# Down projection lags one tile further: four-deep hidden-tile buffers, the finish steps moved one slot later, and the transposed output staged in the residual buffer

A Trainium2 kernel in raw Bass, reviewed for correctness before it was run.

## The reference

~~~python
import numpy as np
import jax
import jax.numpy as jnp
def _softmax(x, axis=-1):
    return jax.nn.softmax(x, axis=axis)
def _gelu(x):
    return jax.nn.gelu(x, approximate=True)
def _silu(x):
    return jax.nn.silu(x)
def _sigmoid(x):
    return jax.nn.sigmoid(x)
def _layernorm(x, axis=-1, eps=1e-05):
    m = jnp.mean(x, axis=axis, keepdims=True)
    v = jnp.var(x, axis=axis, keepdims=True)
    return (x - m) / jnp.sqrt(v + eps)
def _scatter_add(tgt, idx, src, axis=0):
    return tgt.at[idx].add(src)
def _segment_sum(src, seg, n):
    return jax.ops.segment_sum(src, seg, n)
kernel_name = 'mk_seq_postln_d1_jaxref_r8_9f4dc8'
def setup_inputs(seed: int=0):
    np.random.seed(seed)
    _w = jnp.asarray
    def _L0_attn_setup():
        import jax, jax.numpy as jnp
        import numpy as np
        HID = 128
        NH = 4
        HD = HID // NH
        KS = 4
        C = 64
        EPS = 1e-05
        B = 4
        L = 512
        def _causal_dwconv(x, w):
            xc = jnp.moveaxis(x, 1, 2)
            y = jax.lax.conv_general_dilated(xc, w, window_strides=(1,), padding=[(w.shape[-1] - 1, 0)], dimension_numbers=('NCH', 'OIH', 'NCH'), feature_group_count=w.shape[0])
            return jnp.moveaxis(jax.nn.silu(y), 1, 2)
        def _forward(x, Wq, Wk, Wv, Wb, conv_q, conv_k, conv_v, g, Wo):
            Bx, Lx, _ = x.shape
            N = Lx // C
            q = _causal_dwconv(x @ Wq, conv_q).reshape(Bx, Lx, NH, HD)
            k = _causal_dwconv(x @ Wk, conv_k).reshape(Bx, Lx, NH, HD)
            v = _causal_dwconv(x @ Wv, conv_v).reshape(Bx, Lx, NH, HD)
            q = q / jnp.linalg.norm(q, axis=-1, keepdims=True)
            k = k / jnp.linalg.norm(k, axis=-1, keepdims=True)
            beta = jax.nn.sigmoid(x @ Wb)
            Q = q.reshape(Bx, N, C, NH, HD)
            K = k.reshape(Bx, N, C, NH, HD)
            V = v.reshape(Bx, N, C, NH, HD)
            bta = beta.reshape(Bx, N, C, NH, 1)
            Kb = K * bta
            Vb = V * bta
            A = jnp.einsum('bnihd,bnjhd->bnij', Kb, K)
            T0 = jnp.eye(C, dtype=x.dtype) - jnp.tril(A, -1)
            col = jnp.arange(C)
            def body(i, T):
                row = jax.lax.dynamic_slice_in_dim(T, i, 1, axis=2)[:, :, 0]
                acc = jnp.einsum('bnj,bnjc->bnc', row, T)
                new_row = jnp.where(col < i, row + acc, row)
                return jax.lax.dynamic_update_slice_in_dim(T, new_row[:, :, None, :], i, axis=2)
            T = jax.lax.fori_loop(1, C, body, T0)
            W = jnp.einsum('bnij,bnjhd->bnihd', T, Kb)
            U = jnp.einsum('bnij,bnjhd->bnihd', T, Vb)
            def chunk_step(S, inp):
                q_i, k_i, w_i, u0 = inp
                Sd = jnp.diagonal(S, axis1=-2, axis2=-1)
                u_i = u0 - w_i * Sd[:, None]
                o_inter = q_i * Sd[:, None]
                A_i = jnp.tril(jnp.einsum('bchd,bchd->bc', q_i, k_i))
                o_intra = A_i[:, :, None, None] * u_i
                S = S + jnp.einsum('bchd,bche->bhde', k_i, u_i)
                return (S, o_inter + o_intra)
            xs = tuple((jnp.moveaxis(a, 1, 0) for a in (Q, K, W, U)))
            S0 = jnp.zeros((Bx, NH, HD, HD), x.dtype)
            S, O = jax.lax.scan(chunk_step, S0, xs)
            o = jnp.moveaxis(O, 0, 1).reshape(Bx, Lx, NH, HD)
            o = o * jax.lax.rsqrt(jnp.mean(o * o, axis=-1, keepdims=True) + EPS) * g
            out = o.reshape(Bx, Lx, NH * HD) @ Wo
            return (out, S)
        def _reference_tuple_inner(x, Wq, Wk, Wv, Wb, conv_q, conv_k, conv_v, g, Wo):
            return _forward(x, Wq, Wk, Wv, Wb, conv_q, conv_k, conv_v, g, Wo)
        key = jax.random.key(seed)
        ks = jax.random.split(key, 9)
        return {'x': jax.random.normal(ks[0], (B, L, HID), jnp.float32), 'Wq': jax.random.normal(ks[1], (HID, HID), jnp.float32) * 0.02, 'Wk': jax.random.normal(ks[2], (HID, HID), jnp.float32) * 0.02, 'Wv': jax.random.normal(ks[3], (HID, HID), jnp.float32) * 0.02, 'Wb': jax.random.normal(ks[4], (HID, NH), jnp.float32) * 0.02, 'conv_q': jax.random.normal(ks[5], (HID, 1, KS), jnp.float32) * 0.5, 'conv_k': jax.random.normal(ks[6], (HID, 1, KS), jnp.float32) * 0.5, 'conv_v': jax.random.normal(ks[7], (HID, 1, KS), jnp.float32) * 0.5, 'g': jnp.ones((HD,), jnp.float32), 'Wo': jax.random.normal(ks[8], (HID, HID), jnp.float32) * 0.02}
    _L0_attn_in = _L0_attn_setup()
    def _L0_ffn_setup():
        import jax, jax.numpy as jnp
        import numpy as np
        H = 128
        I = 88
        E = 64
        TOP_K = 8
        NG = 8
        TOPK_GROUP = 4
        N_SHARED = 2
        ROUTED_SCALE = 2.5
        S_I = I * N_SHARED
        def _route(x, gate_w, gate_bias):
            T = x.shape[0]
            logits = x @ gate_w.T
            scores = jax.nn.sigmoid(logits)
            scores_for_choice = scores + gate_bias[None, :]
            grp = scores_for_choice.reshape(T, NG, E // NG)
            group_scores = jnp.sum(jax.lax.top_k(grp, 2)[0], axis=-1)
            _, gidx = jax.lax.top_k(group_scores, TOPK_GROUP)
            gmask = jnp.zeros((T, NG), dtype=scores.dtype).at[jnp.arange(T)[:, None], gidx].set(1.0)
            emask = jnp.repeat(gmask, E // NG, axis=1)
            masked = jnp.where(emask > 0, scores_for_choice, 0.0)
            _, topk_idx = jax.lax.top_k(masked, TOP_K)
            topk_w = jnp.take_along_axis(scores, topk_idx, axis=1)
            topk_w = topk_w / (jnp.sum(topk_w, axis=-1, keepdims=True) + 1e-20)
            topk_w = topk_w * ROUTED_SCALE
            rw = jnp.zeros((T, E), dtype=scores.dtype).at[jnp.arange(T)[:, None], topk_idx].add(topk_w)
            return rw
        def _mlp(x, gw, uw, dw):
            return jax.nn.silu(x @ gw.T) * (x @ uw.T) @ dw.T
        key = jax.random.key(seed)
        ks = jax.random.split(key, 10)
        sc = 0.02
        return {'hidden_states': jax.random.normal(ks[0], (1, 128, H), dtype=jnp.float32), 'gate_w': sc * jax.random.normal(ks[1], (E, H), dtype=jnp.float32), 'gate_bias': sc * jax.random.normal(ks[2], (E,), dtype=jnp.float32), 'Wg': sc * jax.random.normal(ks[3], (E, I, H), dtype=jnp.float32), 'Wu': sc * jax.random.normal(ks[4], (E, I, H), dtype=jnp.float32), 'Wd': sc * jax.random.normal(ks[5], (E, H, I), dtype=jnp.float32), 'Sg': sc * jax.random.normal(ks[6], (S_I, H), dtype=jnp.float32), 'Su': sc * jax.random.normal(ks[7], (S_I, H), dtype=jnp.float32), 'Sd': sc * jax.random.normal(ks[8], (H, S_I), dtype=jnp.float32)}
    _L0_ffn_in = _L0_ffn_setup()
    _d = {'L0_attn_x': _L0_attn_in['x'], 'L0_attn_Wq': _L0_attn_in['Wq'], 'L0_attn_Wk': _L0_attn_in['Wk'], 'L0_attn_Wv': _L0_attn_in['Wv'], 'L0_attn_Wb': _L0_attn_in['Wb'], 'L0_attn_conv_q': _L0_attn_in['conv_q'], 'L0_attn_conv_k': _L0_attn_in['conv_k'], 'L0_attn_conv_v': _L0_attn_in['conv_v'], 'L0_attn_g': _L0_attn_in['g'], 'L0_attn_Wo': _L0_attn_in['Wo'], 'L0_ffn_gate_w': _L0_ffn_in['gate_w'], 'L0_ffn_gate_bias': _L0_ffn_in['gate_bias'], 'L0_ffn_Wg': _L0_ffn_in['Wg'], 'L0_ffn_Wu': _L0_ffn_in['Wu'], 'L0_ffn_Wd': _L0_ffn_in['Wd'], 'L0_ffn_Sg': _L0_ffn_in['Sg'], 'L0_ffn_Su': _L0_ffn_in['Su'], 'L0_ffn_Sd': _L0_ffn_in['Sd']}
    _x0 = _d['L0_attn_x']
    _d['L0_attn_x'] = jax.random.normal(jax.random.fold_in(jax.random.key(seed), 1), (8, 512, 128), dtype=_x0.dtype)
    del _x0
    return _d
def reference(L0_attn_x, L0_attn_Wq, L0_attn_Wk, L0_attn_Wv, L0_attn_Wb, L0_attn_conv_q, L0_attn_conv_k, L0_attn_conv_v, L0_attn_g, L0_attn_Wo, L0_ffn_gate_w, L0_ffn_gate_bias, L0_ffn_Wg, L0_ffn_Wu, L0_ffn_Wd, L0_ffn_Sg, L0_ffn_Su, L0_ffn_Sd):
    def _L0_attn_ref(x, Wq, Wk, Wv, Wb, conv_q, conv_k, conv_v, g, Wo):
        import jax, jax.numpy as jnp
        import numpy as np
        HID = 128
        NH = 4
        HD = HID // NH
        KS = 4
        C = 64
        EPS = 1e-05
        B = 4
        L = 512
        def _causal_dwconv(x, w):
            xc = jnp.moveaxis(x, 1, 2)
            y = jax.lax.conv_general_dilated(xc, w, window_strides=(1,), padding=[(w.shape[-1] - 1, 0)], dimension_numbers=('NCH', 'OIH', 'NCH'), feature_group_count=w.shape[0])
            return jnp.moveaxis(jax.nn.silu(y), 1, 2)
        def _forward(x, Wq, Wk, Wv, Wb, conv_q, conv_k, conv_v, g, Wo):
            Bx, Lx, _ = x.shape
            N = Lx // C
            q = _causal_dwconv(x @ Wq, conv_q).reshape(Bx, Lx, NH, HD)
            k = _causal_dwconv(x @ Wk, conv_k).reshape(Bx, Lx, NH, HD)
            v = _causal_dwconv(x @ Wv, conv_v).reshape(Bx, Lx, NH, HD)
            q = q / jnp.linalg.norm(q, axis=-1, keepdims=True)
            k = k / jnp.linalg.norm(k, axis=-1, keepdims=True)
            beta = jax.nn.sigmoid(x @ Wb)
            Q = q.reshape(Bx, N, C, NH, HD)
            K = k.reshape(Bx, N, C, NH, HD)
            V = v.reshape(Bx, N, C, NH, HD)
            bta = beta.reshape(Bx, N, C, NH, 1)
            Kb = K * bta
            Vb = V * bta
            A = jnp.einsum('bnihd,bnjhd->bnij', Kb, K)
            T0 = jnp.eye(C, dtype=x.dtype) - jnp.tril(A, -1)
            col = jnp.arange(C)
            def body(i, T):
                row = jax.lax.dynamic_slice_in_dim(T, i, 1, axis=2)[:, :, 0]
                acc = jnp.einsum('bnj,bnjc->bnc', row, T)
                new_row = jnp.where(col < i, row + acc, row)
                return jax.lax.dynamic_update_slice_in_dim(T, new_row[:, :, None, :], i, axis=2)
            T = jax.lax.fori_loop(1, C, body, T0)
            W = jnp.einsum('bnij,bnjhd->bnihd', T, Kb)
            U = jnp.einsum('bnij,bnjhd->bnihd', T, Vb)
            def chunk_step(S, inp):
                q_i, k_i, w_i, u0 = inp
                Sd = jnp.diagonal(S, axis1=-2, axis2=-1)
                u_i = u0 - w_i * Sd[:, None]
                o_inter = q_i * Sd[:, None]
                A_i = jnp.tril(jnp.einsum('bchd,bchd->bc', q_i, k_i))
                o_intra = A_i[:, :, None, None] * u_i
                S = S + jnp.einsum('bchd,bche->bhde', k_i, u_i)
                return (S, o_inter + o_intra)
            xs = tuple((jnp.moveaxis(a, 1, 0) for a in (Q, K, W, U)))
            S0 = jnp.zeros((Bx, NH, HD, HD), x.dtype)
            S, O = jax.lax.scan(chunk_step, S0, xs)
            o = jnp.moveaxis(O, 0, 1).reshape(Bx, Lx, NH, HD)
            o = o * jax.lax.rsqrt(jnp.mean(o * o, axis=-1, keepdims=True) + EPS) * g
            out = o.reshape(Bx, Lx, NH * HD) @ Wo
            return (out, S)
        def _reference_tuple_inner(x, Wq, Wk, Wv, Wb, conv_q, conv_k, conv_v, g, Wo):
            return _forward(x, Wq, Wk, Wv, Wb, conv_q, conv_k, conv_v, g, Wo)
        return _reference_tuple_inner(x, Wq, Wk, Wv, Wb, conv_q, conv_k, conv_v, g, Wo)[0]
    def _L0_ffn_ref(hidden_states, gate_w, gate_bias, Wg, Wu, Wd, Sg, Su, Sd):
        import jax, jax.numpy as jnp
        import numpy as np
        H = 128
        I = 88
        E = 64
        TOP_K = 8
        NG = 8
        TOPK_GROUP = 4
        N_SHARED = 2
        ROUTED_SCALE = 2.5
        S_I = I * N_SHARED
        def _route(x, gate_w, gate_bias):
            T = x.shape[0]
            logits = x @ gate_w.T
            scores = jax.nn.sigmoid(logits)
            scores_for_choice = scores + gate_bias[None, :]
            grp = scores_for_choice.reshape(T, NG, E // NG)
            group_scores = jnp.sum(jax.lax.top_k(grp, 2)[0], axis=-1)
            _, gidx = jax.lax.top_k(group_scores, TOPK_GROUP)
            gmask = jnp.zeros((T, NG), dtype=scores.dtype).at[jnp.arange(T)[:, None], gidx].set(1.0)
            emask = jnp.repeat(gmask, E // NG, axis=1)
            masked = jnp.where(emask > 0, scores_for_choice, 0.0)
            _, topk_idx = jax.lax.top_k(masked, TOP_K)
            topk_w = jnp.take_along_axis(scores, topk_idx, axis=1)
            topk_w = topk_w / (jnp.sum(topk_w, axis=-1, keepdims=True) + 1e-20)
            topk_w = topk_w * ROUTED_SCALE
            rw = jnp.zeros((T, E), dtype=scores.dtype).at[jnp.arange(T)[:, None], topk_idx].add(topk_w)
            return rw
        def _mlp(x, gw, uw, dw):
            return jax.nn.silu(x @ gw.T) * (x @ uw.T) @ dw.T
        B, S, _ = hidden_states.shape
        x = hidden_states.reshape(B * S, H)
        rw = _route(x, gate_w, gate_bias)
        expert_out = jax.vmap(lambda gw_, uw_, dw_: _mlp(x, gw_, uw_, dw_))(Wg, Wu, Wd)
        routed = jnp.einsum('eth,te->th', expert_out, rw)
        shared = _mlp(x, Sg, Su, Sd)
        out = (routed + shared).reshape(B, S, H)
        return out
    x = L0_attn_x
    x = _layernorm(x + _L0_attn_ref(x, L0_attn_Wq, L0_attn_Wk, L0_attn_Wv, L0_attn_Wb, L0_attn_conv_q, L0_attn_conv_k, L0_attn_conv_v, L0_attn_g, L0_attn_Wo), axis=-1)
    x = _layernorm(x + _L0_ffn_ref(x, L0_ffn_gate_w, L0_ffn_gate_bias, L0_ffn_Wg, L0_ffn_Wu, L0_ffn_Wd, L0_ffn_Sg, L0_ffn_Su, L0_ffn_Sd), axis=-1)
    return x
_drawn_inputs = setup_inputs
def setup_inputs(seed=0):
    import zlib
    import numpy as np
    out = dict(_drawn_inputs(seed))
    spreads = {'L0_attn_g': (1.0, 0.2)}
    factors = {'L0_ffn_gate_w': 8.0,
     'L0_ffn_gate_bias': 8.0,
     'L0_ffn_Wg': 8.0,
     'L0_ffn_Wu': 8.0,
     'L0_ffn_Wd': 8.0,
     'L0_ffn_Sg': 8.0,
     'L0_ffn_Su': 8.0,
     'L0_ffn_Sd': 8.0}
    for name, (base, spread) in spreads.items():
        noise = np.random.default_rng([zlib.crc32(name.encode()), seed]).standard_normal(out[name].shape)
        drawn = base * np.exp(spread * noise) if base else spread * noise
        out[name] = jnp.asarray(drawn.astype(out[name].dtype))
    for name, factor in factors.items():
        out[name] = (out[name] * factor).astype(out[name].dtype)
    return out
~~~

## The kernel before

This version passed the check below.

Parts that the change does not touch are left out, as marked.

~~~python
from contextlib import ExitStack
import concourse.bass as bass
from concourse import mybir
F32 = mybir.dt.float32
F32R = mybir.dt.float32r
U32 = mybir.dt.uint32
ALU = mybir.AluOpType
ACT = mybir.ActivationFunctionType
AX = mybir.AxisListType
P = 128
B, L, D = 8, 512, 128
NH, HD = 4, 32
KS = 4
C = 64
NT = L // P
NC = L // C
LEVELS = 6
E, I, TOPK, NG, GROUPS_KEPT = 64, 88, 8, 8, 4
EG = E // NG
ER = 8
EP = P // ER
RG = E // EP
TPG = I // ER
NR = RG * TPG
NS = 2
NJ = NS + NR
SHARED = NS * I
HIDDEN = SHARED + NR * P
RING = 4
CHUNK = 512
NCHUNK = NR * P // CHUNK
LN_EPS, RMS_EPS = 1e-5, 1e-5
ROUTED_SCALE = 2.5
TAKEN = -3.0e38
HEAD = 8
MAIN = dict(turn_k=0, turn_kb=1, chunk_a=2, levels=3, turn_v=12, xk=13, products=14, sums=15, scan=16, spread=18,
            y=19, tr=20, o=21, osq=22, rms=23, on=27, turn_o=28, wo=29, moments=30, rstd=31, x1=32, x1_turn=34,
            x1_lo=34, logits=35, router=36, route=45, route_dma=45)
PRE = dict(x_load=10, x_hi=18, x_lo=19, conv=(22, 25, 36, 40), silu=(23, 26, 37, 41), sums=(24, 27, 38, 42),
           norms=(27, 30, 39, 43), norm=(29, 32, 41, 45), beta=42, vb=44)
FINISH = dict(y=2, moments=3, rstd=4, norm=5, store=6)
QKV = 3 * D
QKVB = QKV + NH
C_ID, C_ROWS, C_BEFORE, C_ONE = 0, 128, 136, 200
C_ALL = 201
def block_program(nc, x_tok, x_chan, Wq, Wk, Wv, Wb, conv_q, conv_k, conv_v, g_rms, Wo,
                  gate_wT, gate_bias, gateT, upT, downT, shared_gateT, shared_upT, shared_downT,
                  consts, masks, out):
    with ExitStack() as ctx:
        def sb(name, shape, dt=F32):
            return ctx.enter_context(nc.sbuf_tensor(name, shape, dt))
        def bank(name):
            return ctx.enter_context(nc.psum_tensor(name, [P, 512], F32))
        def sem(name):
            return ctx.enter_context(nc.semaphore(name))
        gate_hi, gate_lo = sb("gate_hi", [P, HIDDEN], F32R), sb("gate_lo", [P, HIDDEN], F32R)
        up_hi, up_lo = sb("up_hi", [P, HIDDEN], F32R), sb("up_lo", [P, HIDDEN], F32R)
        down_sh = sb("down_sh", [P, NS, 2, P], F32R)
        down_ring = sb("down_ring", [P, RING, 2, P], F32R)
        down_dram = nc.dram_tensor("down_pairs", [NR, P, 2, P], F32, kind="Internal").ap()
        tap_hi, tap_lo = sb("tap_hi", [P, KS, QKVB], F32R), sb("tap_lo", [P, KS, QKVB], F32R)
# ... lines 62 to 71 left out
        arena = sb("arena", [P, 13 * 512])
        def part(at, n):
            return arena[:, at * 512:(at + n) * 512]
        qkv = part(0, 3).rearrange("p (i c) -> p i c", i=NT)
        kb, vb = part(3, 1).rearrange("p (i c) -> p i c", i=NT), part(4, 1).rearrange("p (i c) -> p i c", i=NT)
# ... lines 77 to 86 left out
        tap_raw = arena[:, 2560:2560 + KS * QKVB].rearrange("p (k n) -> p k n", k=KS)
        small_raw = arena[:, 4608:4608 + 2 * SHARED + E + NS * P + D]
        tanh_b = sb("tanh_b", [P, NT, NH])
        beta = sb("beta", [P, NT, NH])
        head_ss, head_rn = sb("head_ss", [P, NT * 2 * NH]), sb("head_rn", [P, NT * 2 * NH])
        decay, state = sb("decay", [P, NC]), sb("state", [P, NC + 1])
        chunk_sums, addition = sb("chunk_sums", [P, 2 * NC]), sb("addition", [P, NC])
        qk_dot = sb("qk_dot", [P, NT])
        rms_ss, rms_r = sb("rms_ss", [P, NT * NH]), sb("rms_r", [P, NT * NH])
        stats, mean_var, rstd = sb("stats", [P, NT, 6]), sb("mean_var", [P, NT, 2]), sb("rstd", [P, NT])
        var_eps = sb("var_eps", [P, NT])
        stats2, mean_var2, rstd2 = sb("stats2", [P, NT, 6]), sb("mean_var2", [P, NT, 2]), sb("rstd2", [P, NT])
        var_eps2 = sb("var_eps2", [P, NT])
        x1 = [sb(f"x1_{n}", [P, NT, D]) for n in range(2)]
        x1_hi = [sb(f"x1_hi{n}", [P, L], F32R) for n in range(2)]
        x1_lo = [sb(f"x1_lo{n}", [P, L], F32R) for n in range(2)]
        group_sum, group_rank, group_on = sb("group_sum", [P, 32]), sb("group_rank", [P, 32]), sb("group_on", [P, 32])
        top8 = sb("top8", [P, NT, 8])
        weight_sum, weight_inv = sb("weight_sum", [P, NT]), sb("weight_inv", [P, NT])
        routing = sb("routing", [P, NT, E])
        route_rows = sb("route_rows", [P, RG, L])
        expert_rows = sb("expert_rows", [E, L])
        work = sb("work", [P, 6, L])
        act_g, prod, hid = work[:, 0:2, :], work[:, 2:4, :], work[:, 4:6, :]
        hid_hi = sb("hid_hi", [P, 2, L], F32R)
        hid_lo = sb("hid_lo", [P, 2, L], F32R)
        y_chan = sb("y_chan", [P, L])
        r2 = sb("r2", [P, NT, D])
        gate_ps = [bank(f"gate_ps{n}") for n in range(2)]
        up_ps = [bank(f"up_ps{n}") for n in range(2)]
        y_ps = bank("y_ps")
        pa, pb, pc = bank("pa"), bank("pb"), bank("pc")
        ident = const[:, C_ID:C_ID + P]
        eye = ident.unsqueeze(1).broadcast_to([P, NT, P])
        names = """eye_t_set vt_mm vt_done sums_done masks_in consts_in small_in conv_in chunk_in0 chunk_in1 chunk_in2 chunk_in3 chunk_in4 chunk_in5
            half_set zero_set tap_made wo_made small_hi small_lo taps_hi taps_lo
            chunk_hi chunk_lo down_out0 down_out1 shared_in
            x_in0 x_in1 xhi_done xlo_done qkv_mm qkv_act sq_done beta_done ss_done rn_done qk_done vb_done kb_done
            kt_mm kt_done kbt_mm kbt_done eye_set a_mm at_mm nat_done inv0_done invt0_done
            z_mm z_done inv_done invt_done
            xk_mm g_done p1_done p2_done decay_done state_done sdb_mm ksd_done osd_done y_done
            tr_mm u_done dot_done dotr_done dotw_done uw_done o_done osq_done orms_done orr_done on_done
            ont_mm ont_done wo_mm r1_done st_done mv_done ve_done rstd_done x1_done x1t_mm x1hi_done x1lo_done
            logit_mm tanh_done score_done choice_done t_done gs_done gt_done rank_done gon_done mask_done
            masked_done top_done rep_done w_done ws_done wi_done rw_done route_mm route_done
            gate_mm up_mm s_done m_done h_done hhi_done hlo_done down_mm
            ring0 ring1 ring2 ring3 route_in0 route_in1 route_in2 route_in3 sx_done
            yc_done yt_mm r2_done st2_done mv2_done ve2_done rstd2_done ln2_done out_done0""".split()
        s = {n: sem(n) for n in names}
        class Sems:
            pass
        S = type("S", (), s)
        ring_in = [S.ring0, S.ring1, S.ring2, S.ring3]
        chunk_in = [[S.chunk_in0, S.chunk_in1], [S.chunk_in2, S.chunk_in3], [S.chunk_in4, S.chunk_in5]]
        down_out = [S.down_out0, S.down_out1]
        inv_mm = [None] + [sem(f"inv_mm{k}") for k in range(1, LEVELS)]
        invt_mm = [None] + [sem(f"invt_mm{k}") for k in range(1, LEVELS - 1)]
        route_in = [S.route_in0, S.route_in1, S.route_in2, S.route_in3]
        def cols(j):
            return (j * I, (j + 1) * I) if j < NS else (SHARED + (j - NS) * P, SHARED + (j - NS + 1) * P)
        def rows(j):
            return I if j < NS else P
        def blk(ap, i):
            return ap[:, i * P:(i + 1) * P]
        def pairs(n):
            return route_rows[:, 2 * n:2 * n + 2, :].rearrange("p u (t h c) -> p (u t) h c", h=2, c=P)
        def mask_of(level, transposed):
            return mask[:, 2 * level + transposed, :].bitcast(U32).unsqueeze(1).broadcast_to([P, NT, P])
        def as_tiles(ap):
            return ap.rearrange("p (i c) -> p i c", i=NT)
        def some(n):
            return not isinstance(n, int) or n > 0
        def walk(engine, slot):
            for j in range(NJ):
                slot(j, -1, 1, False, True, True, False)
            for j in range(HEAD):
                slot(j, 0, 0, True, True, False, False)
            with engine.Fori(0, B - 3, 2) as b:
                for n in range(2):
                    at = [b + (n + m) for m in range(2)]
                    for m in range(1, 4):
                        engine.to_reg(b + (n + m))
                    for j in range(HEAD, NJ):
                        slot(j, at[0], n, True, True, True, False)
                    for j in range(HEAD):
                        slot(j, at[1], 1 - n, True, True, False, True)
            for j in range(HEAD, NJ):
                slot(j, B - 2, 0, True, True, False, False)
            for j in range(HEAD):
                slot(j, B - 1, 1, True, False, False, True)
            for j in range(HEAD, NJ):
                slot(j, B - 1, 1, True, False, False, False)
            for j in range(HEAD):
# ... lines 180 to 182 left out
        def _(sp):
# ... lines 184 to 192 left out
            def load_columns(c):
                if some(c):
                    sp.wait_ge(S.xlo_done, c)
                sp.dma_start(xc_raw[:, :], x_chan[:, bass.ds(c * L, L)]).then_inc(S.x_in0, 16)
            def load_residual(a):
                if some(a):
                    sp.wait_ge(S.r1_done, a)
                sp.dma_start(x_res[:, :, :], x_tok[bass.ds(a, 1), :, :].rearrange("o (i p) c -> p (o i) c", p=P)
                             ).then_inc(S.x_in1, 16)
            def load_route(a, g):
                used = (a - 1) * NJ + NS + (g + 1) * TPG
                if some(used):
                    sp.wait_ge(S.h_done, used)
                sp.wait_ge(S.route_done, a + 1)
                sp.dma_start(route_rows[:, g, :], expert_rows[g * EP:(g + 1) * EP, :].unsqueeze(1)
                             .broadcast_to([EP, ER, L])).then_inc(route_in[g], 16)
            def load_down(b, j):
                n = (j - NS) % RING
                used = b * NJ + (j - RING + 1 if j - NS >= RING else j - NS - RING + 1)
                if some(used):
                    sp.wait_ge(S.down_mm, used)
                sp.dma_start(down_ring[:, n, :, :].bitcast(F32), down_dram[j - NS]).then_inc(ring_in[n], 16)
            def slot(j, b, n, ffn, main, pre, finish):
                if main and not ffn and j % 3 == 0 and j // 3 < NCHUNK:
                    store_down(j // 3)
                    if j // 3 + 2 < NCHUNK:
                        load_chunk(j // 3 + 2)
                if main and not ffn and j == MAIN["route_dma"]:
                    for m in range(2):
                        sp.wait_ge(down_out[m], 16 * ((NCHUNK + 1 - m) // 2))
# ... lines 223 to 233 left out
                if finish and j == FINISH["store"]:
                    sp.wait_ge(S.ln2_done, b)
                    sp.dma_start(out[bass.ds(b - 1, 1), :, :].rearrange("o (i p) c -> p (o i) c", p=P),
                                 r2[:, :, :]).then_inc(S.out_done0, 16)
            for m, w in enumerate((conv_q, conv_k, conv_v)):
                sp.dma_start(conv_b[:, m * 512:(m + 1) * 512],
# ... lines 240 to 243 left out
            sp.dma_start(small_raw[:, SHARED:2 * SHARED], shared_upT).then_inc(S.small_in, 16)
            sp.dma_start(small_raw[:, 2 * SHARED:at], gate_wT).then_inc(S.small_in, 16)
            sp.dma_start(small_raw[0:I, at:at + NS * P], shared_downT).then_inc(S.small_in, 16)
            sp.dma_start(small_raw[:, at + NS * P:at + NS * P + D], Wo).then_inc(S.small_in, 16)
            for h in range(NH):
                sp.dma_start(g_col[h * HD:(h + 1) * HD, :], g_rms.rearrange("(d o) -> d o", o=1)).then_inc(S.small_in, 16)
# ... lines 250 to 253 left out
            walk(sp, slot)
            sp.wait_ge(S.out_done0, 16 * B)
        @block.gpsimd
        def _(pool):
# ... lines 258 to 269 left out
            def attention(a, j):
# ... lines 271 to 295 left out
                if j == MAIN["rstd"]:
                    pool.wait_ge(S.ve_done, a + 1)
                    pool.tensor_tensor(rstd[:, :], var_eps[:, :], minus_half[:, 0:NT], ALU.pow).then_inc(S.rstd_done, 1)
            def weighted(b, j):
                t, m = b * NJ + j, rows(j)
                if j < NS:
                    w = const[0:I, C_ONE:C_ONE + 1].broadcast_to([I, L])
                else:
                    pool.wait_ge(route_in[(j - NS) // TPG], 16 * (b + 1))
                    w = route_rows[:, (j - NS) // TPG, :]
                pool.wait_ge(S.m_done, t + 1)
                if some(t - 1):
                    pool.wait_ge(S.hlo_done, t - 1)
                pool.tensor_tensor(hid[0:m, j % 2, :], prod[0:m, j % 2, :], w, ALU.mult).then_inc(S.h_done, 1)
            def slot(j, b, n, ffn, main, pre, finish):
                if pre:
                    projections(b + 2, j)
# ... lines 313 to 328 left out
        def _(act):
            def projections(c, j):
                if j == PRE["x_hi"]:
                    act.wait_ge(S.x_in0, 16 * (c + 1))
                    if some(c):
                        act.wait_ge(S.qkv_mm, NT * c)
                    act.activation(xc_hi[:, KS:KS + L], xc_raw[:, :], ACT.Copy).then_inc(S.xhi_done, 1)
                for i in range(NT):
                    if j == PRE["silu"][i]:
                        ps = (pa, pb)[i % 2]
                        act.wait_ge(S.qkv_mm, NT * c + i + 1)
                        if i == 0 and some(c):
                            act.wait_ge(S.osd_done, c)
                            act.wait_ge(S.t_done, c)
# ... lines 343 to 347 left out
            def attention(a, j, n):
                if j == MAIN["turn_k"]:
                    act.wait_ge(S.kt_mm, a + 1)
                    act.activation(k_chan, pa[:, :], ACT.Copy).then_inc(S.kt_done, 1)
                    if some(a):
                        act.wait_ge(S.rw_done, a)
                    act.activation(as_tiles(inv), eye, ACT.Copy).then_inc(S.eye_set, 1)
                if j == MAIN["turn_kb"]:
                    act.wait_ge(S.kbt_mm, a + 1)
                    act.activation(kb_chan, pb[:, :], ACT.Copy, scale=-1.0).then_inc(S.kbt_done, 1)
                    act.activation(as_tiles(inv_t), eye, ACT.Copy).then_inc(S.eye_t_set, 1)
                if j == MAIN["chunk_a"]:
                    act.wait_ge(S.at_mm, a + 1)
                    act.activation(neg_a_t, pa[:, :], ACT.Copy).then_inc(S.nat_done, 1)
                for k in range(1, LEVELS):
                    if j == MAIN["levels"] + 2 * (k - 1):
                        act.wait_ge(S.z_mm, (LEVELS - 1) * a + k)
                        act.activation(z_sb, pb[:, :], ACT.Copy).then_inc(S.z_done, 1)
                if j == MAIN["turn_v"]:
                    act.wait_ge(S.vt_mm, a + 1)
                    act.activation(vb_chan, pa[:, :], ACT.Copy).then_inc(S.vt_done, 1)
                if j == MAIN["scan"]:
                    act.wait_ge(S.state_done, a + 1)
                    act.activation(z_sb.rearrange("p (n c) -> p n c", c=C),
                                   state[:, 0:NC].unsqueeze(2).broadcast_to([P, NC, C]), ACT.Copy).then_inc(S.sx_done, 1)
                if j == MAIN["osq"]:
                    act.wait_ge(S.o_done, a + 1)
                    act.activation(temp1, o_sb, ACT.Square).then_inc(S.osq_done, 1)
                if j == MAIN["turn_o"]:
                    act.wait_ge(S.ont_mm, a + 1)
                    act.activation(on_chan, pc[:, :], ACT.Copy).then_inc(S.ont_done, 1)
                if j == MAIN["x1_turn"]:
                    act.wait_ge(S.x1t_mm, a + 1)
                    act.activation(x1_hi[n][:, :], pc[:, :], ACT.Copy).then_inc(S.x1hi_done, 1)
                if j == MAIN["logits"]:
                    act.wait_ge(S.logit_mm, a + 1)
                    act.activation(score, pc[:, 0:NT * E], ACT.Tanh, scale=0.5).then_inc(S.tanh_done, 1)
                if j == MAIN["route"]:
                    act.wait_ge(S.route_mm, a + 1)
                    if some(a):
                        act.wait_ge(route_in[RG - 1], 16 * a)
                    act.activation(expert_rows[:, :], pc[0:E, :], ACT.Copy).then_inc(S.route_done, 1)
            def silu_tile(b, j):
                t, m = b * NJ + j, rows(j)
                act.wait_ge(S.gate_mm, t + 1)
                if some(t - 1):
                    act.wait_ge(S.m_done, t - 1)
                act.activation(act_g[0:m, j % 2, :], gate_ps[j % 2][0:m, :], ACT.Silu).then_inc(S.s_done, 1)
            def hidden_hi(b, j):
                t, m = b * NJ + j, rows(j)
                act.wait_ge(S.h_done, t + 1)
                if some(t - 1):
                    act.wait_ge(S.down_mm, t - 1)
                act.activation(hid_hi[0:m, j % 2, :], hid[0:m, j % 2, :], ACT.Copy).then_inc(S.hhi_done, 1)
            def chunk_high(c, m):
                n, at = c % 2, SHARED + c * CHUNK
                act.wait_ge(chunk_in[m][n], 16 * (c // 2 + 1))
                if m < 2:
                    act.activation((gate_hi, up_hi)[m][:, at:at + CHUNK], work[:, 2 * m + n, :], ACT.Copy).then_inc(S.chunk_hi, 1)
                else:
                    if c >= 2:
                        act.wait_ge(down_out[n], 16 * (c // 2))
                    act.activation(pairs(n)[:, :, 0, :].bitcast(F32R), work[:, 4 + n, :].rearrange("p (t c) -> p t c", c=P),
                                   ACT.Copy).then_inc(S.chunk_hi, 1)
            def slot(j, b, n, ffn, main, pre, finish):
                if finish and j == FINISH["y"]:
                    act.wait_ge(S.down_mm, NJ * b)
                    act.activation(y_chan[:, :], y_ps[:, :], ACT.Copy).then_inc(S.yc_done, 1)
                if ffn:
                    silu_tile(b, j)
                if ffn and j >= 1:
                    hidden_hi(b, j - 1)
                if finish and j == 0:
                    hidden_hi(b - 1, NJ - 1)
                if main:
                    attention(b + 1, j, 1 - n)
                if pre:
                    projections(b + 2, j)
                if main and not ffn and j // 3 < NCHUNK:
                    chunk_high(j // 3, j % 3)
            act.dma_start(w_raw[:, QKV:QKVB], Wb).then_inc(S.conv_in, 16)
            for m, w in enumerate((Wq, Wk, Wv)):
                act.dma_start(w_raw[:, m * D:(m + 1) * D], w).then_inc(S.conv_in, 16)
            act.dma_start(const[:, :], consts).then_inc(S.consts_in, 16)
            act.wait_ge(S.half_set, 1)
            act.activation(rstd2[:, :], minus_half[:, 0:NT], ACT.Silu)
            at = 2 * SHARED + E
            projections(0, PRE["x_hi"])
            for k in reversed(range(KS)):
                act.wait_ge(S.tap_made, KS - k)
                act.activation(tap_hi[:, k, :], tap_raw[:, k, :], ACT.Copy).then_inc(S.taps_hi, 1)
            act.wait_ge(S.consts_in, 16)
            act.wait_ge(S.small_in, 16 * 9)
            act.activation(gate_hi[:, 0:SHARED], small_raw[:, 0:SHARED], ACT.Copy)
            act.activation(up_hi[:, 0:SHARED], small_raw[:, SHARED:2 * SHARED], ACT.Copy)
            act.activation(router_hi[:, :], small_raw[:, 2 * SHARED:2 * SHARED + E], ACT.Copy)
            act.activation(down_sh[0:I, :, 0, :], small_raw[0:I, at:at + NS * P]
                           .rearrange("p (s c) -> p s c", s=NS), ACT.Copy).then_inc(S.small_hi, 1)
            act.wait_ge(S.taps_lo, KS)
            for j in range(PRE["x_hi"] + 1, NJ):
                projections(0, j)
            walk(act, slot)
        @block.vector
        def _(dve):
            def projections(b, j):
# ... lines 453 to 456 left out
                for i in range(NT):
                    if j == PRE["sums"][i]:
                        dve.wait_ge(S.sq_done, NT * b + i + 1)
                        dve.tensor_reduce(head_ss[:, 8 * i:8 * i + 8], squares[:, i * 2 * D:(i + 1) * 2 * D]
                                          .rearrange("p (g d) -> p g d", d=HD), AX.X, ALU.add).then_inc(S.ss_done, 1)
                    if j == PRE["norm"][i]:
                        dve.wait_ge(S.rn_done, NT * b + i + 1)
                        qk = qkv[:, i, 0:2 * D].rearrange("p (g d) -> p g d", d=HD)
# ... lines 465 to 469 left out
            def attention(b, j, n):
# ... lines 471 to 548 left out
                if j == MAIN["x1_lo"]:
                    dve.wait_ge(S.x1hi_done, b + 1)
                    dve.tensor_tensor(x1_lo[n][:, :], pc[:, :], x1_hi[n][:, :].bitcast(F32),
                                      ALU.subtract).then_inc(S.x1lo_done, 1)
            def moments(b, r, st, mv, ve, ready, st_sem, mv_sem, ve_sem):
                dve.wait_ge(ready, b + 1)
                for i in range(NT):
# ... lines 556 to 640 left out
                    dve.wait_ge(S.w_done, b + 1)
                    dve.tensor_reduce(weight_sum[:, :], tour1.rearrange("p (i e) -> p i e", i=NT), AX.X, ALU.add).then_inc(S.ws_done, 1)
                    dve.wait_ge(S.ws_done, 2 * b + 1)
                    dve.tensor_scalar(weight_sum[:, :], weight_sum[:, :], 1e-20, None, ALU.add).then_inc(S.ws_done, 1)
                    dve.wait_ge(S.ws_done, 2 * b + 2)
                    dve.reciprocal(weight_inv[:, :], weight_sum[:, :]).then_inc(S.wi_done, 1)
                    dve.wait_ge(S.wi_done, b + 1)
                    dve.scalar_tensor_tensor(out=routing[:, :, :], in0=tour1.rearrange("p (i e) -> p i e", i=NT),
                                             scalar=ROUTED_SCALE, in1=weight_inv[:, :].unsqueeze(2).broadcast_to([P, NT, E]),
                                             op0=ALU.mult, op1=ALU.mult).then_inc(S.rw_done, 1)
            def product_tile(b, j):
                t, m = b * NJ + j, rows(j)
                dve.wait_ge(S.s_done, t + 1)
                dve.wait_ge(S.up_mm, t + 1)
                if some(t - 1):
                    dve.wait_ge(S.h_done, t - 1)
                dve.tensor_tensor(prod[0:m, j % 2, :], up_ps[j % 2][0:m, :], act_g[0:m, j % 2, :],
                                  ALU.mult).then_inc(S.m_done, 1)
            def hidden_lo(b, j):
                t, m = b * NJ + j, rows(j)
                dve.wait_ge(S.hhi_done, t + 1)
                if some(t - 1):
                    dve.wait_ge(S.down_mm, t - 1)
                dve.tensor_tensor(hid_lo[0:m, j % 2, :], hid[0:m, j % 2, :], hid_hi[0:m, j % 2, :].bitcast(F32),
                                  ALU.subtract).then_inc(S.hlo_done, 1)
            def last_norm(b, j, n):
                if j == FINISH["y"]:
                    dve.wait_ge(S.yt_mm, b + 1)
                    if some(b):
                        dve.wait_ge(S.out_done0, 16 * b)
                    dve.tensor_tensor(r2[:, :, :], as_tiles(y_ps[:, :]), x1[n][:, :, :], ALU.add).then_inc(S.r2_done, 1)
                if j == FINISH["moments"]:
                    moments(b, r2, stats2, mean_var2, var_eps2, S.r2_done, S.st2_done, S.mv2_done, S.ve2_done)
                if j == FINISH["norm"]:
                    dve.wait_ge(S.rstd2_done, b + 1)
                    normalized(r2, r2, mean_var2, rstd2, S.ln2_done)
            def chunk_low(c, m):
                n, at = c % 2, SHARED + c * CHUNK
                dve.wait_ge(S.chunk_hi, 3 * c + m + 1)
                if m < 2:
                    hi, lo = ((gate_hi, gate_lo), (up_hi, up_lo))[m]
                    dve.tensor_tensor(lo[:, at:at + CHUNK], work[:, 2 * m + n, :], hi[:, at:at + CHUNK].bitcast(F32),
                                      ALU.subtract).then_inc(S.chunk_lo, 1)
                else:
                    dve.tensor_tensor(pairs(n)[:, :, 1, :].bitcast(F32R), work[:, 4 + n, :].rearrange("p (t c) -> p t c", c=P),
                                      pairs(n)[:, :, 0, :], ALU.subtract).then_inc(S.chunk_lo, 1)
            def slot(j, b, n, ffn, main, pre, finish):
                if ffn:
                    product_tile(b, j)
                if ffn and j >= 1:
                    hidden_lo(b, j - 1)
                if finish and j == 0:
                    hidden_lo(b - 1, NJ - 1)
                if finish:
                    last_norm(b - 1, j, 1 - n)
                if main:
                    attention(b + 1, j, 1 - n)
                    router(b + 1, j)
                if pre:
                    projections(b + 2, j)
                if main and not ffn and j // 3 < NCHUNK:
                    chunk_low(j // 3, j % 3)
            dve.memset(xc_hi[:, 0:KS].bitcast(F32), 0.0)
            dve.memset(xc_lo[:, 0:KS].bitcast(F32), 0.0)
            dve.memset(state[:, 0:1], 0.0).then_inc(S.zero_set, 1)
            dve.wait_ge(S.conv_in, 16 * 7)
            for k in reversed(range(KS)):
                dve.tensor_tensor(tap_raw[:, k, 0:QKV], w_raw[:, 0:QKV],
                                  conv_b.rearrange("p (n k) -> p n k", k=KS)[:, :, k], ALU.mult)
                dve.tensor_copy(tap_raw[:, k, QKV:QKVB], w_raw[:, QKV:QKVB]).then_inc(S.tap_made, 1)
            for k in reversed(range(KS)):
# ... lines 712 to 716 left out
            dve.wait_ge(S.small_in, 16 * 9)
            at = 2 * SHARED + E + NS * P
            dve.tensor_scalar(wo_g[:, :], small_raw[:, at:at + D], g_col[:, 0:1], None, ALU.mult).then_inc(S.wo_made, 1)
            dve.wait_ge(S.small_hi, 1)
            dve.tensor_tensor(gate_lo[:, 0:SHARED], small_raw[:, 0:SHARED], gate_hi[:, 0:SHARED].bitcast(F32), ALU.subtract)
            dve.tensor_tensor(up_lo[:, 0:SHARED], small_raw[:, SHARED:2 * SHARED], up_hi[:, 0:SHARED].bitcast(F32), ALU.subtract)
            dve.tensor_tensor(router_lo[:, :], small_raw[:, 2 * SHARED:2 * SHARED + E], router_hi[:, :].bitcast(F32), ALU.subtract)
            dve.tensor_tensor(down_sh[0:I, :, 1, :], small_raw[0:I, 2 * SHARED + E:at].rearrange("p (s c) -> p s c", s=NS),
                              down_sh[0:I, :, 0, :].bitcast(F32), ALU.subtract).then_inc(S.small_lo, 1)
            dve.wait_ge(S.masks_in, 16 * 2)
            for j in range(PRE["x_lo"] + 1, NJ):
                projections(0, j)
            walk(dve, slot)
        @block.tensor
        def _(pe):
            def three(ps, lhs, rhs, start=True, stop=True):
                pe.matmul(ps, lhs[0], rhs[0], start=start, stop=False)
                pe.matmul(ps, lhs[0], rhs[1], start=False, stop=False)
                return pe.matmul(ps, lhs[1], rhs[0], start=False, stop=stop)
            def tiles(ps, lhs, rhs):
                for i in range(NT):
                    mm = pe.matmul(blk(ps, i), lhs(i), rhs(i), start=True, stop=True)
                return mm
            def turned(ps, src):
                for i in range(NT):
                    mm = pe.transpose(blk(ps, i), src(i), ident)
                return mm
            def projections(c, j):
                for i in range(NT):
# ... lines 746 to 749 left out
                    pe.wait_ge(S.xlo_done, c + 1)
                    if half == 0 and i < 2 and some(c):
                        pe.wait_ge((S.osd_done, S.u_done)[i], c)
                    if half == 0 and i >= 2:
                        pe.wait_ge(S.qkv_act, NT * c + i - 1)
                    for k in ((3, 2), (1, 0))[half]:
                        if i == 0 and not some(c):
                            pe.wait_ge(S.taps_lo, KS - k)
                        m = QKVB if k == KS - 1 else QKV
# ... lines 759 to 763 left out
            def attention(a, j, n):
# ... lines 765 to 770 left out
                if j == MAIN["chunk_a"]:
                    pe.wait_ge(S.kt_done, a + 1)
                    pe.wait_ge(S.kbt_done, a + 1)
                    if some(a):
                        pe.wait_ge(S.route_done, a)
                    tiles(pc, lambda i: blk(kb_chan, i), lambda i: blk(k_chan, i)).then_inc(S.a_mm, 1)
# ... lines 777 to 810 left out
                if j == MAIN["logits"]:
                    pe.wait_ge(S.x1lo_done, a + 1)
                    for i in range(NT):
                        mm = three(pc[:, i * E:(i + 1) * E], (blk(x1_hi[n], i), blk(x1_lo[n], i)),
                                   (router_hi[:, :], router_lo[:, :]))
                    mm.then_inc(S.logit_mm, 1)
                if j == MAIN["route"]:
                    pe.wait_ge(S.zero_set, 1)
                    pe.wait_ge(S.rw_done, a + 1)
                    for i in range(NT):
                        mm = pe.transpose(pc[0:E, i * P:(i + 1) * P], routing[:, i, :], ident)
                    mm.then_inc(S.route_mm, 1)
            def gate_up(b, j, n):
                lo, hi = cols(j)
                t, m = b * NJ + j, rows(j)
                x = (x1_hi[n][:, :], x1_lo[n][:, :])
                if j == 0:
                    pe.wait_ge(S.x1lo_done, b + 1)
                if some(t - 1):
                    pe.wait_ge(S.s_done, t - 1)
                three(gate_ps[j % 2][0:m, :], (gate_hi[:, lo:hi], gate_lo[:, lo:hi]), x).then_inc(S.gate_mm, 1)
                if some(t - 1):
                    pe.wait_ge(S.m_done, t - 1)
                three(up_ps[j % 2][0:m, :], (up_hi[:, lo:hi], up_lo[:, lo:hi]), x).then_inc(S.up_mm, 1)
            def down(b, j):
                t, m = b * NJ + j, rows(j)
                if j >= NS:
                    n = (j - NS) % RING
                    pe.wait_ge(ring_in[n], 16 * (b * (NR // RING) + (j - NS) // RING + 1))
                    w = down_ring[:, n, 0, :], down_ring[:, n, 1, :]
                else:
                    w = down_sh[0:m, j, 0, :], down_sh[0:m, j, 1, :]
                pe.wait_ge(S.hlo_done, t + 1)
                if j == 0 and some(b):
                    pe.wait_ge(S.r2_done, b)
                three(y_ps[:, :], w, (hid_hi[0:m, j % 2, :], hid_lo[0:m, j % 2, :]), start=(j == 0),
                      stop=(j == NJ - 1)).then_inc(S.down_mm, 1)
            def slot(j, b, n, ffn, main, pre, finish):
                if ffn and not finish and j == 0:
                    pe.wait_ge(S.chunk_lo, 3 * NCHUNK)
                    pe.wait_ge(S.small_lo, 1)
                if ffn:
                    gate_up(b, j, n)
                if finish and j == FINISH["y"]:
                    pe.wait_ge(S.yc_done, b)
                    turned(y_ps, lambda i: blk(y_chan, i)).then_inc(S.yt_mm, 1)
                if main:
                    attention(b + 1, j, 1 - n)
                if pre:
                    projections(b + 2, j)
                if ffn and j >= 2:
                    down(b, j - 2)
                if finish and j < 2:
                    down(b - 1, NJ - 2 + j)
            pe.wait_ge(S.consts_in, 16)
            pe.wait_ge(S.zero_set, 1)
            for j in range(NJ):
                projections(0, j)
            pe.wait_ge(S.wo_made, 1)
            pe.wait_ge(S.small_lo, 1)
            walk(pe, slot)
def kernel(**inputs):
    import numpy as np
    import concourse.bacc as bacc
    from concourse.bass_utils import run_bass_kernel_spmd
    def laid(name):
        return np.ascontiguousarray(inputs[name])
    x = laid("L0_attn_x")
    by_tile = lambda w: np.ascontiguousarray(
        w.reshape(RG, EP, TPG, ER, D).transpose(4, 0, 2, 1, 3).reshape(D, NR * P))
    wd = laid("L0_ffn_Wd").reshape(RG, EP, D, TPG, ER).transpose(1, 4, 0, 3, 2).reshape(P, NR * P)
    sd = laid("L0_ffn_Sd").T.reshape(NS, I, D).transpose(1, 0, 2).reshape(I, NS * D)
    consts = np.zeros((P, C_ALL), np.float32)
    t = np.arange(P)
# ... lines 885 to 905 left out
    args = [nc.dram_tensor(n, a.shape, mybir.dt.from_np(a.dtype), kind="ExternalInput").ap() for n, a in arrays.items()]
    args.append(nc.dram_tensor("out", (B, L, D), F32, kind="ExternalOutput").ap())
    block_program(nc, *args)
    r = run_bass_kernel_spmd(nc, [arrays], core_ids=[0])
    return r.results[0]["out"]
~~~

## The change

The down-projection matmuls now run three slots behind the gate/up matmuls instead of two, so the TensorEngine waits less often for the silu, product, weighting and hi/lo split of a tile. To allow this, `hid_hi` and `hid_lo` grow from two places to four, chosen by the global tile number modulo `HB`, and the closing steps of a block move one slot later. To pay for part of the space, `y_chan` stops being its own tensor and becomes a flat view of `r2`. The wait on the previous output store moves to the ScalarEngine, which is now the first writer of that memory.

~~~diff
--- before.py
+++ after.py
@@ -37,9 +37,11 @@
             y=19, tr=20, o=21, osq=22, rms=23, on=27, turn_o=28, wo=29, moments=30, rstd=31, x1=32, x1_turn=34,
             x1_lo=34, logits=35, router=36, route=45, route_dma=45)
 PRE = dict(x_load=10, x_hi=18, x_lo=19, conv=(22, 25, 36, 40), silu=(23, 26, 37, 41), sums=(24, 27, 38, 42),
            norms=(27, 30, 39, 43), norm=(29, 32, 41, 45), beta=42, vb=44)
-FINISH = dict(y=2, moments=3, rstd=4, norm=5, store=6)
+FINISH = dict(y=3, moments=4, rstd=5, norm=6, store=7)
+LAG = 3
+HB = 4
 QKV = 3 * D
 QKVB = QKV + NH
 C_ID, C_ROWS, C_BEFORE, C_ONE = 0, 128, 136, 200
 C_ALL = 201
@@ -107,12 +109,12 @@
         route_rows = sb("route_rows", [P, RG, L])
         expert_rows = sb("expert_rows", [E, L])
         work = sb("work", [P, 6, L])
         act_g, prod, hid = work[:, 0:2, :], work[:, 2:4, :], work[:, 4:6, :]
-        hid_hi = sb("hid_hi", [P, 2, L], F32R)
-        hid_lo = sb("hid_lo", [P, 2, L], F32R)
-        y_chan = sb("y_chan", [P, L])
+        hid_hi = sb("hid_hi", [P, HB, L], F32R)
+        hid_lo = sb("hid_lo", [P, HB, L], F32R)
         r2 = sb("r2", [P, NT, D])
+        y_chan = r2[:, :, :].rearrange("p i c -> p (i c)")
         gate_ps = [bank(f"gate_ps{n}") for n in range(2)]
         up_ps = [bank(f"up_ps{n}") for n in range(2)]
         y_ps = bank("y_ps")
         pa, pb, pc = bank("pa"), bank("pb"), bank("pc")
@@ -153,8 +155,10 @@
         def mask_of(level, transposed):
             return mask[:, 2 * level + transposed, :].bitcast(U32).unsqueeze(1).broadcast_to([P, NT, P])
         def as_tiles(ap):
             return ap.rearrange("p (i c) -> p i c", i=NT)
+        def place(j, n):
+            return (n * NJ + j) % HB
         def some(n):
             return not isinstance(n, int) or n > 0
         def walk(engine, slot):
             for j in range(NJ):
@@ -392,14 +396,14 @@
                 act.wait_ge(S.gate_mm, t + 1)
                 if some(t - 1):
                     act.wait_ge(S.m_done, t - 1)
                 act.activation(act_g[0:m, j % 2, :], gate_ps[j % 2][0:m, :], ACT.Silu).then_inc(S.s_done, 1)
-            def hidden_hi(b, j):
-                t, m = b * NJ + j, rows(j)
+            def hidden_hi(b, j, n):
+                t, m, at = b * NJ + j, rows(j), place(j, n)
                 act.wait_ge(S.h_done, t + 1)
-                if some(t - 1):
-                    act.wait_ge(S.down_mm, t - 1)
-                act.activation(hid_hi[0:m, j % 2, :], hid[0:m, j % 2, :], ACT.Copy).then_inc(S.hhi_done, 1)
+                if some(t - HB + 1):
+                    act.wait_ge(S.down_mm, t - HB + 1)
+                act.activation(hid_hi[0:m, at, :], hid[0:m, j % 2, :], ACT.Copy).then_inc(S.hhi_done, 1)
             def chunk_high(c, m):
                 n, at = c % 2, SHARED + c * CHUNK
                 act.wait_ge(chunk_in[m][n], 16 * (c // 2 + 1))
                 if m < 2:
@@ -411,15 +415,17 @@
                                    ACT.Copy).then_inc(S.chunk_hi, 1)
             def slot(j, b, n, ffn, main, pre, finish):
                 if finish and j == FINISH["y"]:
                     act.wait_ge(S.down_mm, NJ * b)
-                    act.activation(y_chan[:, :], y_ps[:, :], ACT.Copy).then_inc(S.yc_done, 1)
+                    if some(b - 1):
+                        act.wait_ge(S.out_done0, 16 * (b - 1))
+                    act.activation(y_chan, y_ps[:, :], ACT.Copy).then_inc(S.yc_done, 1)
                 if ffn:
                     silu_tile(b, j)
                 if ffn and j >= 1:
-                    hidden_hi(b, j - 1)
+                    hidden_hi(b, j - 1, n)
                 if finish and j == 0:
-                    hidden_hi(b - 1, NJ - 1)
+                    hidden_hi(b - 1, NJ - 1, 1 - n)
                 if main:
                     attention(b + 1, j, 1 - n)
                 if pre:
                     projections(b + 2, j)
@@ -655,20 +661,18 @@
                 if some(t - 1):
                     dve.wait_ge(S.h_done, t - 1)
                 dve.tensor_tensor(prod[0:m, j % 2, :], up_ps[j % 2][0:m, :], act_g[0:m, j % 2, :],
                                   ALU.mult).then_inc(S.m_done, 1)
-            def hidden_lo(b, j):
-                t, m = b * NJ + j, rows(j)
+            def hidden_lo(b, j, n):
+                t, m, at = b * NJ + j, rows(j), place(j, n)
                 dve.wait_ge(S.hhi_done, t + 1)
-                if some(t - 1):
-                    dve.wait_ge(S.down_mm, t - 1)
-                dve.tensor_tensor(hid_lo[0:m, j % 2, :], hid[0:m, j % 2, :], hid_hi[0:m, j % 2, :].bitcast(F32),
+                if some(t - HB + 1):
+                    dve.wait_ge(S.down_mm, t - HB + 1)
+                dve.tensor_tensor(hid_lo[0:m, at, :], hid[0:m, j % 2, :], hid_hi[0:m, at, :].bitcast(F32),
                                   ALU.subtract).then_inc(S.hlo_done, 1)
             def last_norm(b, j, n):
                 if j == FINISH["y"]:
                     dve.wait_ge(S.yt_mm, b + 1)
-                    if some(b):
-                        dve.wait_ge(S.out_done0, 16 * b)
                     dve.tensor_tensor(r2[:, :, :], as_tiles(y_ps[:, :]), x1[n][:, :, :], ALU.add).then_inc(S.r2_done, 1)
                 if j == FINISH["moments"]:
                     moments(b, r2, stats2, mean_var2, var_eps2, S.r2_done, S.st2_done, S.mv2_done, S.ve2_done)
                 if j == FINISH["norm"]:
@@ -687,11 +691,11 @@
             def slot(j, b, n, ffn, main, pre, finish):
                 if ffn:
                     product_tile(b, j)
                 if ffn and j >= 1:
-                    hidden_lo(b, j - 1)
+                    hidden_lo(b, j - 1, n)
                 if finish and j == 0:
-                    hidden_lo(b - 1, NJ - 1)
+                    hidden_lo(b - 1, NJ - 1, 1 - n)
                 if finish:
                     last_norm(b - 1, j, 1 - n)
                 if main:
                     attention(b + 1, j, 1 - n)
@@ -831,20 +835,20 @@
                 three(gate_ps[j % 2][0:m, :], (gate_hi[:, lo:hi], gate_lo[:, lo:hi]), x).then_inc(S.gate_mm, 1)
                 if some(t - 1):
                     pe.wait_ge(S.m_done, t - 1)
                 three(up_ps[j % 2][0:m, :], (up_hi[:, lo:hi], up_lo[:, lo:hi]), x).then_inc(S.up_mm, 1)
-            def down(b, j):
-                t, m = b * NJ + j, rows(j)
+            def down(b, j, n):
+                t, m, at = b * NJ + j, rows(j), place(j, n)
                 if j >= NS:
-                    n = (j - NS) % RING
-                    pe.wait_ge(ring_in[n], 16 * (b * (NR // RING) + (j - NS) // RING + 1))
-                    w = down_ring[:, n, 0, :], down_ring[:, n, 1, :]
+                    k = (j - NS) % RING
+                    pe.wait_ge(ring_in[k], 16 * (b * (NR // RING) + (j - NS) // RING + 1))
+                    w = down_ring[:, k, 0, :], down_ring[:, k, 1, :]
                 else:
                     w = down_sh[0:m, j, 0, :], down_sh[0:m, j, 1, :]
                 pe.wait_ge(S.hlo_done, t + 1)
                 if j == 0 and some(b):
                     pe.wait_ge(S.r2_done, b)
-                three(y_ps[:, :], w, (hid_hi[0:m, j % 2, :], hid_lo[0:m, j % 2, :]), start=(j == 0),
+                three(y_ps[:, :], w, (hid_hi[0:m, at, :], hid_lo[0:m, at, :]), start=(j == 0),
                       stop=(j == NJ - 1)).then_inc(S.down_mm, 1)
             def slot(j, b, n, ffn, main, pre, finish):
                 if ffn and not finish and j == 0:
                     pe.wait_ge(S.chunk_lo, 3 * NCHUNK)
@@ -857,12 +861,12 @@
                 if main:
                     attention(b + 1, j, 1 - n)
                 if pre:
                     projections(b + 2, j)
-                if ffn and j >= 2:
-                    down(b, j - 2)
-                if finish and j < 2:
-                    down(b - 1, NJ - 2 + j)
+                if ffn and j >= LAG:
+                    down(b, j - LAG, n)
+                if finish and j < LAG:
+                    down(b - 1, NJ - LAG + j, 1 - n)
             pe.wait_ge(S.consts_in, 16)
             pe.wait_ge(S.zero_set, 1)
             for j in range(NJ):
                 projections(0, j)
~~~

## The check

The check is the build for the chip, then a run in the instruction-level simulator with its race detector on. The run must end, and the outputs must be finite and agree with the reference within bounds. The ways it can end:

A. it passes
B. a data race: two accesses to the same memory (SBUF, PSUM or DRAM) that nothing orders, a PSUM bank conflict among them
C. a semaphore race: a wait that different increments can meet, or an increment or clear that is not ordered with a wait and can change what the wait sees
D. deadlock or hang: instructions wait on each other for ever, whether the build finds the cycle, the simulator stops, or the run times out
E. NaN or inf turns up in an output or on the way
F. wrong values: finite, but they differ from the reference by more than the check allows
G. a read of memory that was never written or still holds another tile's data, or an access out of bounds
H. the build refuses the kernel: no space, an operand or instruction that the hardware rules do not allow, or a check of the builder such as low-precision accumulation
I. the chip stops the program with an error

## The review, before the run

**Place index.** `place(j, n)` is `(n * NJ + j) % HB`, with NJ = 46 and 46 % 4 = 2. The true tile number t = 46b + j gives t % 4 = (2b + j) % 4, so the index equals t % 4 if n is the parity of b. In `walk`, `at[0]` = b+n goes with n, `at[1]` goes with 1-n, block 6 with 0 and block 7 with 1. The finish calls pass `b - 1` with `1 - n`, which is again the right parity. The last call of `walk` is hidden, but `last_norm` already needed n = 0 there.

**Reuse of hid_hi and hid_lo.** Tile t overwrites the place of t-4. Its matmuls finish at `down_mm` = t-3, and both writers wait for `t - HB + 1` = t-3. For t ≤ 3 in block 0 there is no wait and none is needed. The reader waits `hlo_done >= t + 1`, which implies `hhi_done`. `hid` keeps two places, guarded by Pool's `hlo_done >= t - 1`; NJ is even, so parity holds across blocks.

**Progress with LAG = 3.** ACT and DVE split tile t in slot t+1 and need down(t-4), which PE issues in slot t-1. At a block boundary, down(b-1, 43..45) runs in slots 0..2. ACT's y copy in slot 3 waits for `NJ * b`, met at the end of PE slot 2. PE slot 2 needs `kt_done` and `kbt_done` from ACT slots 0 and 1, so no cycle forms. PE slot 3 transposes, then down(b, 0) waits for `r2_done`. DVE gives that in slot 3 before its attention work.

**SP waits.** `load_down` counts downs, not slots, so its `used` stays correct. The ring has four places. Even if SP asked for tile (b, 5) early, it would wait for down(b-1, 45) in PE slot 2 of block b. That needs the shared tiles (b, 0) and (b, 1), which use no route row.

**y_chan as a view of r2.** This is the riskiest ordering.
- The ACT write for finish b replaces block b-2's result, whose store brings `out_done0` to 16(b-1). ACT waits for exactly that.
- The next store cannot be issued until this ACT copy has led to `ln2_done`, so no second DMA can fill the count.
- DVE's earlier work on `r2` is ordered through `ln2_done`, the store and `out_done0`.
- DVE's new write to `r2` waits for `yt_mm`, attached to the last transpose that reads `y_chan`. The removed DVE wait is therefore covered through ACT and PE.
- At b = 1 inside the loop the wait value is 0, as DVE's was before.

**y_ps.** The order is last down, ACT copy (`yc_done`), transposes (`yt_mm`), DVE add (`r2_done`), next down(b, 0). This is unchanged.

**Finish slots.** y, moments, rstd, norm and store sit at 3 to 7, inside `range(HEAD)` with HEAD = 8. `x1[n]` is read in slot 3 and rewritten at slot 32 by the same engine, whose wait on `r2_done` in slot 4 stands between the two.

**Shapes and numerics.** The `p i c -> p (i c)` merge is contiguous and `blk` still slices it. Shared tiles write and read only 0:88. The matmul operands and summation order do not change.

**Space.** This deserves the least trust, because some allocations are hidden. The hidden tiles add 8 KiB and the alias returns 2 KiB. Visible tensors plus an estimate of the hidden ones (masks about 6 KiB, x buffers about 8 KiB) come to roughly 206 KiB per partition. The Trainium skill's SBUF page gives about 208 KiB usable on trn2. It should fit narrowly; without the alias it probably would not.

Chances: A 82%, B 3%, C 1%, D 4%, E 0.5%, F 2%, G 1%, H 6%, I 0.5%.

Forecast: A

## The result

The version passed the check.

## Why

**Places of the hidden tiles.** The constants give NJ = 46 and HB = 4. `return (n * NJ + j) % HB` uses the block's parity, not the block number. That equals the running tile number modulo 4 because two blocks make 92 tiles, a multiple of 4. Reuse therefore always comes exactly four tiles later, across block boundaries too. Both writers wait for the matmuls of tile t-4 with `act.wait_ge(S.down_mm, t - HB + 1)` and the same line on `dve`.

- With `j % HB` alone, tile 44 (block 0, j = 44) and tile 46 (block 1, j = 0) would share place 0. The wait for tile 46 covers only tile 42, so tile 44 could be overwritten before its matmuls read it.
- With HB = 3, the parity form also fails. Tile 91 (block 1, j = 45) gets place 1, and tile 93 (block 2, j = 1) gets place 1 as well, while the wait covers only tile 90.

Neither variant was run.

**The finish step against the lag.** In the TensorEngine's `slot`, the order is `gate_up`, then the `y_chan` transposes, then attention and projections, then `down`. With LAG = 3, `down(b - 1, 45)` is issued at the end of slot 2. The transposes come in slot 3, ahead of `down(b, 0)` at the end of that slot. So `FINISH["y"]` has to equal LAG.

- Left at 2, the transposes of slot 2 would wait for `yc_done`. The ScalarEngine's copy would wait for `down_mm` at `NJ * b`, whose last increment stands later in the same TensorEngine slot. Neither could go on.
- At 4, `down(b, 0)` in slot 3 would wait for `r2_done`. That needs `yt_mm`, which stands in slot 4 of the same in-order stream.

Neither value was run. The later steps end at `store=7`, the last index of `range(HEAD)`.

**`y_chan` inside `r2`.** The ScalarEngine is now the first writer for each finished block, and it waits with `act.wait_ge(S.out_done0, 16 * (b - 1))`. That count means the stores of blocks 0 to b-2 have landed. The store of block b-1 waits for `ln2_done`, which depends on this copy, so it cannot supply any part of the count. The earlier VectorEngine accesses to `r2` are ordered through `ln2_done`, the store and `out_done0`.

The VectorEngine's add into `r2` waits for `yt_mm`, which is attached to the last transpose reading `y_chan`. Its own wait on the store could go, because the chain `out_done0`, `yc_done`, `yt_mm` now carries it. Had the wait stayed only on the VectorEngine, no wait on `out_done0` would stand ahead of the copy. That slip was not run.

**Ring and hid.** `load_down` counts finished down tiles through `down_mm`, so the later slot does not change its values. `hid` keeps two places, guarded by `pool.wait_ge(S.hlo_done, t - 1)`. The rename from `n` to `k` in `down` keeps the ring index apart from the new parity argument.

**Space.** The hidden tiles grow by 8 KiB per partition and the alias returns 2 KiB. The build accepted the total.

**Not settled.** The pass does not show how much space is left, nor whether the alias was necessary. It does not show whether the longer lag saves time. It also does not show that each wait is needed on its own, since no run with a wait removed is shown. The hidden lines, including the last slot call of `walk`, are covered only by the pass itself.

## On a chip

The pass does not show that the longer lag saves any time on a chip; no timing is shown. The Trainium skill's ScalarE page says activations are evaluated from approximating tables, and nothing shown says how closely the simulator's Silu and Tanh follow them, so the numerical margin on a chip is open.

## The review in hindsight

The review was right. The deciding step was the arithmetic "46 % 4 = 2", which turned the parity form of `place` into the running tile number modulo 4, followed by matching that distance to the wait on t-3. The chain through `out_done0`, `yc_done` and `yt_mm` then closed the aliasing question, including the point that no second store can fill the count.

One real gap is that the progress check traced the chosen values without stating the rule behind them. It found that "PE slot 3 transposes, then down(b, 0) waits for `r2_done`", but did not say that `FINISH["y"]` must equal LAG, with one value lower or higher locking up. The slot order in the TensorEngine's code shows this.

Space was named as the least trusted place on an estimate of hidden allocations. The build settled that it fits, but not the estimate of about 206 KiB, nor the remark that it would probably not fit without the alias.

## What to carry to other kernels

When a ring index is built from a loop parity instead of the full count, check that two trips' worth of tiles is a multiple of the ring depth, then count the reuse distance across the boundary and compare it with the wait. When a pipeline stage is moved later, move every step that consumes its last result or frees its accumulator, and read the order inside the slot to see whether both neighbouring values would lock up. When one buffer becomes a view of another, find the new first writer, give it a wait for each earlier read or write of that memory that nothing else orders before it, and show that the old wait is implied by a chain of semaphores before dropping it.
